# A change to a kernel

A Trainium2 kernel in Tile for eight cores. Each change is traced through the code before it is run; then its result is given, and at the end why.

## The reference

~~~python
import numpy as np
import jax
import jax.numpy as jnp
def _softmax(x, axis=-1):
    return jax.nn.softmax(x, axis=axis)
def _gelu(x):
    return jax.nn.gelu(x, approximate=True)
def _silu(x):
    return jax.nn.silu(x)
def _sigmoid(x):
    return jax.nn.sigmoid(x)
def _layernorm(x, axis=-1, eps=1e-05):
    m = jnp.mean(x, axis=axis, keepdims=True)
    v = jnp.var(x, axis=axis, keepdims=True)
    return (x - m) / jnp.sqrt(v + eps)
def _scatter_add(tgt, idx, src, axis=0):
    return tgt.at[idx].add(src)
def _segment_sum(src, seg, n):
    return jax.ops.segment_sum(src, seg, n)
kernel_name = 'mk_adaln_ffn_d1_seqx_r4_71960d'
def setup_float32(seed: int=0):
    np.random.seed(seed)
    _w = jnp.asarray
    def _rec_inputs():
        import jax
        import jax.numpy as jnp
        _rk = jax.random.key(0)
        x = -0.000125 + 0.9999 * jax.random.normal(jax.random.fold_in(_rk, 1), (64, 64, 1024), jnp.float32)
        _lenS = 64 - jax.random.randint(jax.random.fold_in(_rk, 7), (64,), 0, max(1, 64 // 4) + 1, jnp.int32)
        _lenS2 = 64 - jax.random.randint(jax.random.fold_in(_rk, 8), (64,), 0, max(1, 64 // 4) + 1, jnp.int32)
        cond_128 = 0.0061147 + 1.02565 * jax.random.normal(jax.random.fold_in(_rk, 11), (64, 128), jnp.float32)
        fside_S_0 = -0.022604 + 0.987366 * jax.random.normal(jax.random.fold_in(_rk, 12), (64,), jnp.float32)
        return (x, cond_128, fside_S_0)
    x, cond_128, fside_S_0 = _rec_inputs()
    def _L0_cond_setup():
        import jax, jax.numpy as jnp
        import numpy as np
        from jax import lax
        N, C_IN, L = (32, 64, 1024)
        C_OUT, K, GROUPS = (64, 9, 4)
        C_DIM, PAD, STRIDE = (128, 4, 1)
        key = jax.random.key(0)
        k1, k2, k3, k4, k5 = jax.random.split(key, 5)
        x = jax.random.normal(k1, (N, C_IN, L), dtype=jnp.float32)
        c = jax.random.normal(k2, (N, C_DIM), dtype=jnp.float32)
        weight = jax.random.normal(k3, (C_OUT, C_IN // GROUPS, K), dtype=jnp.float32)
        c_weight = jax.random.normal(k4, (C_OUT, C_DIM), dtype=jnp.float32)
        bias = jax.random.normal(k5, (C_OUT,), dtype=jnp.float32)
        return {'x': x, 'c': c, 'weight': weight, 'c_weight': c_weight, 'bias': bias}
    _L0_cond_all = _L0_cond_setup()
    _L0_cond_in = {k: v for k, v in _L0_cond_all.items() if k in ('weight', 'c_weight')}
    del _L0_cond_all
    def _L0_ffn_setup():
        import jax, jax.numpy as jnp
        import numpy as np
        C_CLAMP = 0.5
        EPS = 1e-06
        key = jax.random.key(0)
        ks = jax.random.split(key, 6)
        B_, S, D, O, R, E = (4, 512, 1024, 1024, 16, 8)
        x = jax.random.normal(ks[0], (B_, S, D), dtype=jnp.float32)
        W = jax.random.normal(ks[1], (O, D), dtype=jnp.float32) * (1.0 / np.sqrt(D))
        b = jax.random.normal(ks[2], (O,), dtype=jnp.float32) * 0.01
        A = jax.random.normal(ks[3], (E, D, R), dtype=jnp.float32) * (1.0 / np.sqrt(D))
        Bm = jax.random.normal(ks[4], (E, R, O), dtype=jnp.float32) * (1.0 / np.sqrt(R))
        p_scores = jax.random.uniform(ks[5], (E,), dtype=jnp.float32)
        return {'x': x, 'W': W, 'b': b, 'A': A, 'B': Bm, 'p_scores': p_scores}
    _L0_ffn_all = _L0_ffn_setup()
    _L0_ffn_in = {k: v for k, v in _L0_ffn_all.items() if k in ('W', 'b', 'A', 'B', 'p_scores')}
    del _L0_ffn_all
    return {'x': x, 'cond_128': cond_128, 'fside_S_0': fside_S_0, 'L0_cond_weight': _L0_cond_in['weight'], 'L0_cond_c_weight': _L0_cond_in['c_weight'], 'L0_ffn_W': _L0_ffn_in['W'], 'L0_ffn_b': _L0_ffn_in['b'], 'L0_ffn_A': _L0_ffn_in['A'], 'L0_ffn_B': _L0_ffn_in['B'], 'L0_ffn_p_scores': _L0_ffn_in['p_scores']}
def reference_float32(x, cond_128, fside_S_0, L0_cond_weight, L0_cond_c_weight, L0_ffn_W, L0_ffn_b, L0_ffn_A, L0_ffn_B, L0_ffn_p_scores):
    import jax
    import jax.numpy as jnp
    def _L0_cond_ref(x, c, weight, c_weight, bias):
        import jax, jax.numpy as jnp
        import numpy as np
        from jax import lax
        N, C_IN, L = (32, 64, 1024)
        C_OUT, K, GROUPS = (64, 9, 4)
        C_DIM, PAD, STRIDE = (128, 4, 1)
        out = lax.conv_general_dilated(x, weight, window_strides=(STRIDE,), padding=[(PAD, PAD)], dimension_numbers=('NCH', 'OIH', 'NCH'), feature_group_count=GROUPS)
        ctx = jnp.einsum('nd,od->no', c, c_weight)
        out = out + ctx[:, :, None] + bias[None, :, None]
        return out
    def _L0_ffn_ref(x, W, b, A, B, p_scores):
        import jax, jax.numpy as jnp
        import numpy as np
        C_CLAMP = 0.5
        EPS = 1e-06
        z = jnp.einsum('bsd,od->bso', x, W) + b
        u = jnp.einsum('bsd,edr->ebsr', x, A)
        m = jnp.einsum('ebsr,ero,e->bso', u, B, p_scores)
        norm_z = jnp.linalg.norm(z, axis=-1, keepdims=True)
        norm_m = jnp.linalg.norm(m, axis=-1, keepdims=True)
        gamma = jnp.minimum(C_CLAMP * norm_z / (norm_m + EPS), 1.0)
        return z + gamma * m
    x = x + _L0_ffn_ref(_L0_cond_ref(x, cond_128, L0_cond_weight, L0_cond_c_weight, fside_S_0), L0_ffn_W, L0_ffn_b, L0_ffn_A, L0_ffn_B, L0_ffn_p_scores)
    return x
_drawn_inputs = setup_float32
def setup_float32(seed=0):
    import zlib
    import numpy as np
    out = dict(_drawn_inputs(seed))
    spreads = {}
    factors = {'L0_ffn_b': 64.0}
    for name, (base, spread) in spreads.items():
        noise = np.random.default_rng([zlib.crc32(name.encode()), seed]).standard_normal(out[name].shape)
        drawn = base * np.exp(spread * noise) if base else spread * noise
        out[name] = jnp.asarray(drawn.astype(out[name].dtype))
    for name, factor in factors.items():
        out[name] = (out[name] * factor).astype(out[name].dtype)
    return out
def setup_inputs():
    return {k: jnp.asarray(v).astype(jnp.bfloat16) for k, v in setup_float32(0).items()}
def reference(**inputs):
    out = reference_float32(**{k: v.astype(jnp.float32) for k, v in inputs.items()})
    return jax.tree.map(lambda v: v.astype(jnp.bfloat16), out)
~~~

## The kernel

This version passes the check below.

~~~python
from concourse import mybir
from concourse.libnrt import (
    PhysicalAddress,
    get_dma_mask_from_physical,
    logical_to_physical_core_id,
)
F32 = mybir.dt.float32
BF16 = mybir.dt.bfloat16
ACT = mybir.ActivationFunctionType
ALU = mybir.AluOpType
P = 128
NB = 8
NT = 4
NP = 8
D = 1024
GV = (0, 1)
SENDERS = ((1, 2, 3), (4, 5, 6, 7))
def input_shard_spec():
    return {
        "x": (("core_a", "core_b", "hbm"), None, None),
        "cond_128": (("core_a", "core_b", "hbm"), None),
    }
def kernel(tc, ins, outs):
    nc = tc.nc
    x, cond = ins["x"], ins["cond_128"]
    bias, cw, ccw = ins["fside_S_0"], ins["L0_cond_weight"], ins["L0_cond_c_weight"]
    W, bf, A, Bm, ps = (ins["L0_ffn_" + k] for k in ("W", "b", "A", "B", "p_scores"))
    x, cond, bias, cw, ccw, W, bf, A, Bm, ps = (
        h[tuple(slice(None) for _ in h.shape)] for h in (x, cond, bias, cw, ccw, W, bf, A, Bm, ps)
    )
    out_rows = outs[0][:, :, :].rearrange("n c l -> (n c) l").rearrange("(r t p) j -> t p r j", r=8, t=NT)
    with (
        tc.tile_pool(name="const", bufs=1) as cp,
        tc.tile_pool(name="work", bufs=2) as wp,
        tc.psum_pool(name="psb", bufs=1) as pb,
        tc.psum_pool(name="pss", bufs=2) as psm,
        tc.manual_schedule(),
    ):
        recv = [cp.tile([P, 7, D], BF16, name=f"recv{t}") for t in range(NT)]
        K = [[pb.tile([P, 512], F32, name=f"K{i}{j}", tag=f"K{i}{j}") for j in range(2)] for i in range(3)]
        w_nat = cp.tile([64, 16, 9], BF16, name="w_nat")
        nc.sync.dma_start(out=w_nat[:], in_=cw)
        warm = cp.tile([P, 512], BF16, name="warm")
        nc.vector.memset(warm[:], 0.0)
        act_warm = cp.tile([1, 8], F32, name="act_warm")
        nc.vector.memset(act_warm[:], 1.0)
        nc.scalar.activation(act_warm[:], act_warm[:], ACT.Sqrt)
        ident = cp.tile([P, P], BF16, name="ident")
        nc.gpsimd.memset(ident[:], 0.0)
        mask = cp.tile([64, 2, 4], BF16, name="mask")
        nc.gpsimd.memset(mask[:], 1.0)
        nc.gpsimd.affine_select(
            out=ident[:], in_=ident[:], compare_op=ALU.not_equal, fill=1.0,
            base=0, pattern=[[-1, P]], channel_multiplier=1,
        )
        nc.gpsimd.affine_select(
            out=mask[:], in_=mask[:], compare_op=ALU.is_ge, fill=0.0,
            base=0, pattern=[[0, 2], [-16, 4]], channel_multiplier=1,
        )
        nc.gpsimd.affine_select(
            out=mask[:], in_=mask[:], compare_op=ALU.is_ge, fill=0.0,
            base=15, pattern=[[0, 2], [16, 4]], channel_multiplier=-1,
        )
        cond_sb = cp.tile([NB, 128], BF16, name="cond_sb")
        nc.gpsimd.dma_start(out=cond_sb[:], in_=cond)
        ccw_sb = cp.tile([64, 128], BF16, name="ccw_sb")
        nc.gpsimd.dma_start(out=ccw_sb[:], in_=ccw)
        bias_sb = cp.tile([1, 64], BF16, name="bias_sb")
        nc.gpsimd.dma_start(out=bias_sb[:], in_=bias.unsqueeze(0))
        x_pad = [cp.tile([P, D + 8], BF16, name=f"x{t}") for t in range(NT)]
        for t in range(NT):
            nc.gpsimd.memset(x_pad[t][:, 0:4], 0.0)
            nc.gpsimd.memset(x_pad[t][:, D + 4 : D + 8], 0.0)
        ones = cp.tile([P, P], BF16, name="ones")
        nc.gpsimd.memset(ones[:], 1.0)
        with tc.collective(
            replica_groups=[list(range(8))], shared_outs=[r[:] for r in recv], sems=2 * NT
        ) as cc:
            def load_x(t):
                nc.sync.dma_start(
                    out=x_pad[t][:, 4 : D + 4],
                    in_=x[2 * t : 2 * t + 2].rearrange("n c l -> (n c) l"),
                )
            wd, wn = {}, {}
            def load_w(g):
                j0 = 256 * g
                if g in GV:
                    wd[g] = cp.tile([P, 8, 256], BF16, name=f"wd{g}")
                    for q in range(4):
                        nc.sync.dma_start(
                            out=wd[g][32 * q : 32 * q + 32],
                            in_=W[j0 : j0 + 256, 256 * q : 256 * q + 256].rearrange(
                                "(m i) l -> i m l", i=32
                            ),
                        )
                else:
                    wn[g] = cp.tile([P, 2, D], BF16, name=f"wn{g}")
                    for k in range(2):
                        nc.sync.dma_start(
                            out=wn[g][:, k], in_=W[j0 + k * P : j0 + (k + 1) * P, :]
                        )
            load_x(0)
            load_w(2)
            load_w(0)
            a_nat = cp.tile([P, 8, NP * 16], BF16, name="a_nat")
            nc.sync.dma_start(out=a_nat[:], in_=A.rearrange("e (b p) r -> b e (p r)", p=NP))
            load_x(1)
            load_w(1)
            b_sb = cp.tile([P, D], BF16, name="b_sb")
            nc.sync.dma_start(out=b_sb[:], in_=Bm.rearrange("e r o -> (e r) o"))
            load_w(3)
            load_x(2)
            load_x(3)
            ps_sb = cp.tile([P, 1], BF16, name="ps_sb")
            nc.gpsimd.dma_start(out=ps_sb[:], in_=ps.unsqueeze(1).to_broadcast([8, 16]).unsqueeze(2))
            bf_sb = cp.tile([P, 512], BF16, name="bf_sb")
            for j in range(2):
                nc.gpsimd.dma_start(
                    out=bf_sb[32 * j : 32 * j + 1, :], in_=bf[j * 512 : (j + 1) * 512].unsqueeze(0)
                )
            for _ in range(7):
                nc.tensor.matmul(K[0][0][:], lhsT=warm[:, 0:P], rhs=warm[:], start=True, stop=True)
            E = cp.tile([64, 9, 8, 16], BF16, name="E")
            v_ps = psm.tile([P, 9, 64], BF16, name="v_ps", tag="sm")
            V = cp.tile([P, 9, 64], BF16, name="V")
            for k0 in range(0, 9, 3):
                nc.vector.tensor_tensor(
                    out=E[:, k0 : k0 + 3],
                    in0=w_nat[:, :, k0 : k0 + 3].rearrange("o c k -> o k c").unsqueeze(2).to_broadcast([64, 3, 8, 16]),
                    in1=mask[:].rearrange("o a g -> o (a g)").unsqueeze(1).unsqueeze(3).to_broadcast([64, 3, 8, 16]),
                    op=ALU.mult,
                )
            for r in range(9):
                nc.tensor.transpose(
                    v_ps[:, 8 - r, :], E[:, r].rearrange("o n c -> o (n c)"), ident[0:64, 0:64]
                )
            nc.vector.tensor_copy(out=V[:], in_=v_ps[:])
            ps_f = cp.tile([P, 1], F32, name="ps_f")
            ctxb = cp.tile([P, NB, 64], F32, name="ctxb")
            cT = cp.tile([P, 72], BF16, name="cT")
            condb = cp.tile([P, NB, P], BF16, name="condb")
            def ctx_t():
                c_ps = psm.tile([P, 72], BF16, name="c_ps", tag="sm")
                nc.tensor.transpose(c_ps[:, 0:8], cond_sb[:], ident[0:8, 0:8])
                nc.tensor.transpose(c_ps[:, 8:72], ccw_sb[:], ident[0:64, 0:64])
                nc.scalar.copy(out=cT[:], in_=c_ps[:])
                nc.gpsimd.tensor_copy(out=condb[:], in_=cT[:, 0:8].unsqueeze(2).to_broadcast([P, NB, P]))
            def ctx_m():
                ctx_ps = psm.tile([P, NB, 64], F32, name="ctx_ps", tag="sm")
                for n in range(NB):
                    nc.tensor.matmul(
                        ctx_ps[:, n], lhsT=condb[:, n], rhs=cT[:, 8:72], start=n == 0, stop=False,
                        skip_group_check=True,
                    )
                nc.tensor.matmul(
                    ctx_ps[:], lhsT=ones[0:1, :], rhs=bias_sb[:].unsqueeze(1).to_broadcast([1, NB, 64]),
                    start=False, stop=True, skip_group_check=True,
                )
                nc.scalar.copy(out=ctxb[:], in_=ctx_ps[:])
            yT = [cp.tile([P, NP, P], BF16, name=f"yT{t}") for t in range(NT)]
            order = [7] + [i for i in range(16) if i not in (7, 8)] + [8]
            def conv_mm(t, cps):
                for i, s in enumerate(order):
                    p0, p1 = max(0, s - 8), min(7, s)
                    r0, npz = 8 - s + p0, p1 - p0 + 1
                    for q in range(4):
                        n2, h = q // 2, q % 2
                        rows = slice(32 * q, 32 * q + 32)
                        nc.tensor.matmul(
                            cps[n2][h][:, p0 * 32 : (p1 + 1) * 32],
                            lhsT=x_pad[t][rows, s : s + 8 * 127 + 1 : 8],
                            rhs=V[rows, r0 : r0 + npz, h * 32 : h * 32 + 32],
                            start=i == 0, stop=i == 15, tile_position=(32 * q, 0),
                            skip_group_check=True,
                        )
            def conv_evac(t, cps):
                for q in range(4):
                    n2, h = q // 2, q % 2
                    o = n2 * 64 + h * 32
                    nc.vector.tensor_tensor(
                        out=yT[t][:, :, o : o + 32],
                        in0=cps[n2][h][:, 0:256].rearrange("b (p o) -> b p o", p=NP),
                        in1=ctxb[:, 2 * t + n2, h * 32 : h * 32 + 32].unsqueeze(1).to_broadcast([P, NP, 32]),
                        op=ALU.add,
                    )
            a_sb = cp.tile([P, NP, 8, 16], BF16, name="a_sb")
            wT = [cp.tile([P, NP, 256], BF16, name=f"wT{g}") for g in range(4)]
            def w_dve(g, k):
                nc.vector.transpose(
                    out=wT[g][:, :, k * P : (k + 1) * P].rearrange("b p (m i) -> b m p i", i=32),
                    in_=wd[g][:, 4 * k : 4 * k + 4].rearrange("q m (a p) -> q m p a", p=NP),
                )
            def w_pe(g, k):
                w_ps = psm.tile([P, NP, P], BF16, name="w_ps", tag="sm")
                for p in range(NP):
                    nc.tensor.transpose(w_ps[:, p], wn[g][:, k, p::8], ident[:])
                nc.scalar.copy(out=wT[g][:, :, k * P : (k + 1) * P], in_=w_ps[:])
            def bias_mm(z_ps):
                for j in range(2):
                    nc.tensor.matmul(
                        z_ps[j][:], lhsT=ones[32 * j : 32 * j + 1, :], rhs=bf_sb[32 * j : 32 * j + 1, :],
                        start=True, stop=False, tile_position=(32 * j, 0), skip_group_check=True,
                    )
            def z_mm(t, z_ps, g, c0, cn):
                o = (g % 2) * 256 + c0
                for p in range(NP):
                    nc.tensor.matmul(
                        z_ps[g // 2][:, o : o + cn], lhsT=yT[t][:, p],
                        rhs=wT[g][:, p, c0 : c0 + cn],
                        start=False, stop=p == NP - 1, skip_group_check=True,
                    )
            uT = [None] * NT
            def u_mm(t):
                u_ps = psm.tile([P, P], F32, name="u_ps", tag="sm")
                for p in range(NP):
                    nc.tensor.matmul(
                        u_ps[:], lhsT=a_sb[:, p].rearrange("b e r -> b (e r)"), rhs=yT[t][:, p],
                        start=p == 0, stop=p == NP - 1,
                    )
                uT[t] = wp.tile([P, P], BF16, name="uT")
                nc.scalar.activation(uT[t][:], u_ps[:], ACT.Copy, scale=ps_f[:])
            st = [cp.tile([P, 8], F32, name=f"st{t}") for t in range(NT)]
            def m_mm(t, m_ps):
                for j in range(2):
                    nc.tensor.matmul(
                        m_ps[j][:], lhsT=uT[t][:], rhs=b_sb[:, j * 512 : (j + 1) * 512],
                        start=True, stop=True,
                    )
                s = st[t]
                for j in range(2):
                    junk = wp.tile([P, 512], BF16, name="junk")
                    nc.scalar.activation(junk[:], m_ps[j][:], ACT.Square, accum_out=s[:, j : j + 1])
                nc.scalar.activation(s[:, 2:3], s[:, 1:2], ACT.Sqrt, bias=s[:, 0:1])
                nc.vector.tensor_scalar(
                    out=s[:, 3:4], in0=s[:, 2:3], scalar1=1e-6, scalar2=2.0, op0=ALU.add, op1=ALU.mult,
                )
                nc.vector.reciprocal(s[:, 3:4], s[:, 3:4])
            zx = [None] * NT
            def z_half(t, z_ps, j):
                js = slice(j * 512, (j + 1) * 512)
                if j == 0:
                    zx[t] = wp.tile([P, D], F32, name="zx")
                junk = wp.tile([P, 512], BF16, name="junkz")
                nc.scalar.activation(junk[:], z_ps[j][:], ACT.Square, accum_out=st[t][:, 4 + j : 5 + j])
                nc.vector.tensor_tensor(
                    out=zx[t][:, js], in0=z_ps[j][:], in1=x_pad[t][:, 4 + j * 512 : 516 + j * 512],
                    op=ALU.add,
                )
            o_sb = [cp.tile([P, D], BF16, name=f"o{t}") for t in range(NT)]
            def fin(t, m_ps):
                s = st[t]
                nc.scalar.activation(s[:, 6:7], s[:, 5:6], ACT.Sqrt, bias=s[:, 4:5])
                nc.vector.tensor_scalar(
                    out=s[:, 7:8], in0=s[:, 6:7], scalar1=s[:, 3:4], scalar2=1.0,
                    op0=ALU.mult, op1=ALU.min,
                )
                for j in range(2):
                    js = slice(j * 512, (j + 1) * 512)
                    nc.vector.scalar_tensor_tensor(
                        out=o_sb[t][:, js], in0=m_ps[j][:], scalar=s[:, 7:8], in1=zx[t][:, js],
                        op0=ALU.mult, op1=ALU.add,
                    )
                send(tc, cc, t, recv[t], o_sb[t], out_rows[t])
            ctx_t()
            w_pe(2, 0)
            ctx_m()
            w_pe(2, 1)
            nc.gpsimd.tensor_copy(out=ps_f[:], in_=ps_sb[:])
            nc.gpsimd.tensor_copy(out=a_sb[:], in_=a_nat[:].rearrange("b e (p r) -> b p e r", p=NP))
            conv_mm(0, (K[1], K[2]))
            w_dve(0, 0)
            conv_evac(0, (K[1], K[2]))
            w_dve(0, 1)
            bias_mm(K[0])
            z_mm(0, K[0], 2, 0, 256)
            z_mm(0, K[0], 0, 0, 128)
            u_mm(0)
            z_mm(0, K[0], 0, 128, 128)
            conv_mm(1, (K[1], K[2]))
            w_dve(1, 0)
            w_dve(1, 1)
            conv_evac(1, (K[1], K[2]))
            w_pe(3, 0)
            z_mm(0, K[0], 1, 0, 256)
            m_mm(0, K[1])
            w_pe(3, 1)
            z_half(0, K[0], 0)
            z_mm(0, K[0], 3, 0, 128)
            u_mm(1)
            z_mm(0, K[0], 3, 128, 128)
            z_half(0, K[0], 1)
            fin(0, K[1])
            a, b, c = 2, 0, 1
            for t in range(1, NT):
                z_ps, cps = K[a], (K[b], K[c])
                bias_mm(z_ps)
                z_mm(t, z_ps, 0, 0, 256)
                z_mm(t, z_ps, 1, 0, 256)
                z_half(t, z_ps, 0)
                if t + 1 < NT:
                    conv_mm(t + 1, cps)
                    conv_evac(t + 1, cps)
                z_mm(t, z_ps, 2, 0, 256)
                m_mm(t, cps[0])
                if t + 1 < NT:
                    u_mm(t + 1)
                z_mm(t, z_ps, 3, 0, 256)
                z_half(t, z_ps, 1)
                fin(t, cps[0])
                a, b, c = c, a, b
def send(tc, cc, t, recv, o_sb, out_rows):
    nc = tc.nc
    for arm in tc.SwitchCoreId([mybir.EngineType.Pool, mybir.EngineType.SP], n=256):
        rank = arm.logical % 8
        base = arm.logical - rank
        node = arm.node_id_4
        root = logical_to_physical_core_id(base, node, trn_type="TRN2")
        if rank == 0:
            if t == 0:
                cc.wait_entry_barrier(synchronizes=[recv[:]])
            nc.sync.dma_start(out=out_rows[:, 0, :], in_=o_sb[:])
            for i, ranks in enumerate(SENDERS):
                inc = 0
                for r in ranks:
                    ph = logical_to_physical_core_id(base + r, node, trn_type="TRN2")
                    inc += bin(get_dma_mask_from_physical(ph, root)).count("1")
                a, b = ranks[0], ranks[-1] + 1
                cc.wait_inc(cc.sems[2 * t + i], inc, acquire=[recv[:, a - 1 : b - 1, :]])
                nc.sync.dma_start(out=out_rows[:, a:b, :], in_=recv[:, a - 1 : b - 1, :])
        else:
            pa = PhysicalAddress.from_phys(root, node_id=node)
            i = [i for i, ranks in enumerate(SENDERS) if rank in ranks][0]
            cc.remote_dma(
                recv[:, rank - 1, :], o_sb[:], remote_sem=cc.sems[2 * t + i], pid=pa.pnc,
                routing_id=pa.rid, dma_engine_mask=get_dma_mask_from_physical(arm.pa.phys, root),
            )
~~~

## The check

Each version is built for the chip and then run in the instruction-level simulator with its race detector on. The run must end, and the outputs must be finite and agree with the reference within bounds. A version can fail by a data race, a semaphore race, a deadlock, NaN or inf, wrong values, a read of memory that it has not written, or a refusal by the build. The simulator fills memory that was never written with NaN and refuses most reads of bytes that still belong to an earlier tile. Tile gives a tile its slot at its first write; tiles of one tag take their slots in the order in which the code first writes them, while other ready work may be reordered; a deadlock over slots is found when the kernel is built.

## Change 1, to the kernel above

~~~diff
--- before.py
+++ after.py
@@ -13,8 +13,8 @@
 NT = 4
 NP = 8
 D = 1024
-GV = (0, 1)
-SENDERS = ((1, 2, 3), (4, 5, 6, 7))
+GV = (0, 1, 2)
+PIECES = ((0, 512), (512, 1024))
 def input_shard_spec():
     return {
         "x": (("core_a", "core_b", "hbm"), None, None),
@@ -40,6 +40,10 @@
         K = [[pb.tile([P, 512], F32, name=f"K{i}{j}", tag=f"K{i}{j}") for j in range(2)] for i in range(3)]
         w_nat = cp.tile([64, 16, 9], BF16, name="w_nat")
         nc.sync.dma_start(out=w_nat[:], in_=cw)
+        cond_sb = cp.tile([NB, 128], BF16, name="cond_sb")
+        nc.scalar.dma_start(out=cond_sb[:], in_=cond)
+        ccw_sb = cp.tile([64, 128], BF16, name="ccw_sb")
+        nc.scalar.dma_start(out=ccw_sb[:], in_=ccw)
         warm = cp.tile([P, 512], BF16, name="warm")
         nc.vector.memset(warm[:], 0.0)
         act_warm = cp.tile([1, 8], F32, name="act_warm")
@@ -61,12 +65,10 @@
             out=mask[:], in_=mask[:], compare_op=ALU.is_ge, fill=0.0,
             base=15, pattern=[[0, 2], [16, 4]], channel_multiplier=-1,
         )
-        cond_sb = cp.tile([NB, 128], BF16, name="cond_sb")
-        nc.gpsimd.dma_start(out=cond_sb[:], in_=cond)
-        ccw_sb = cp.tile([64, 128], BF16, name="ccw_sb")
-        nc.gpsimd.dma_start(out=ccw_sb[:], in_=ccw)
         bias_sb = cp.tile([1, 64], BF16, name="bias_sb")
         nc.gpsimd.dma_start(out=bias_sb[:], in_=bias.unsqueeze(0))
+        ps_sb = cp.tile([P, 1], BF16, name="ps_sb")
+        nc.gpsimd.dma_start(out=ps_sb[:], in_=ps.unsqueeze(1).to_broadcast([8, 16]).unsqueeze(2))
         x_pad = [cp.tile([P, D + 8], BF16, name=f"x{t}") for t in range(NT)]
         for t in range(NT):
             nc.gpsimd.memset(x_pad[t][:, 0:4], 0.0)
@@ -74,7 +76,7 @@
         ones = cp.tile([P, P], BF16, name="ones")
         nc.gpsimd.memset(ones[:], 1.0)
         with tc.collective(
-            replica_groups=[list(range(8))], shared_outs=[r[:] for r in recv], sems=2 * NT
+            replica_groups=[list(range(8))], shared_outs=[r[:] for r in recv], sems=len(PIECES) * NT
         ) as cc:
             def load_x(t):
                 nc.sync.dma_start(
@@ -100,26 +102,28 @@
                             out=wn[g][:, k], in_=W[j0 + k * P : j0 + (k + 1) * P, :]
                         )
             load_x(0)
-            load_w(2)
             load_w(0)
+            load_w(3)
+            load_w(1)
             a_nat = cp.tile([P, 8, NP * 16], BF16, name="a_nat")
             nc.sync.dma_start(out=a_nat[:], in_=A.rearrange("e (b p) r -> b e (p r)", p=NP))
             load_x(1)
-            load_w(1)
+            load_w(2)
             b_sb = cp.tile([P, D], BF16, name="b_sb")
             nc.sync.dma_start(out=b_sb[:], in_=Bm.rearrange("e r o -> (e r) o"))
-            load_w(3)
+            bf_bc = cp.tile([P, D], BF16, name="bf_bc")
+            nc.sync.dma_start(out=bf_bc[:], in_=bf.unsqueeze(0).to_broadcast([P, D]))
             load_x(2)
             load_x(3)
-            ps_sb = cp.tile([P, 1], BF16, name="ps_sb")
-            nc.gpsimd.dma_start(out=ps_sb[:], in_=ps.unsqueeze(1).to_broadcast([8, 16]).unsqueeze(2))
-            bf_sb = cp.tile([P, 512], BF16, name="bf_sb")
-            for j in range(2):
-                nc.gpsimd.dma_start(
-                    out=bf_sb[32 * j : 32 * j + 1, :], in_=bf[j * 512 : (j + 1) * 512].unsqueeze(0)
-                )
             for _ in range(7):
                 nc.tensor.matmul(K[0][0][:], lhsT=warm[:, 0:P], rhs=warm[:], start=True, stop=True)
+            cT = cp.tile([P, 72], BF16, name="cT")
+            condb = cp.tile([P, NB, P], BF16, name="condb")
+            c_ps = psm.tile([P, 72], BF16, name="c_ps", tag="sm")
+            nc.tensor.transpose(c_ps[:, 0:8], cond_sb[:], ident[0:8, 0:8])
+            nc.tensor.transpose(c_ps[:, 8:72], ccw_sb[:], ident[0:64, 0:64])
+            nc.scalar.copy(out=cT[:], in_=c_ps[:])
+            nc.gpsimd.tensor_copy(out=condb[:], in_=cT[:, 0:8].unsqueeze(2).to_broadcast([P, NB, P]))
             E = cp.tile([64, 9, 8, 16], BF16, name="E")
             v_ps = psm.tile([P, 9, 64], BF16, name="v_ps", tag="sm")
             V = cp.tile([P, 9, 64], BF16, name="V")
@@ -137,14 +141,6 @@
             nc.vector.tensor_copy(out=V[:], in_=v_ps[:])
             ps_f = cp.tile([P, 1], F32, name="ps_f")
             ctxb = cp.tile([P, NB, 64], F32, name="ctxb")
-            cT = cp.tile([P, 72], BF16, name="cT")
-            condb = cp.tile([P, NB, P], BF16, name="condb")
-            def ctx_t():
-                c_ps = psm.tile([P, 72], BF16, name="c_ps", tag="sm")
-                nc.tensor.transpose(c_ps[:, 0:8], cond_sb[:], ident[0:8, 0:8])
-                nc.tensor.transpose(c_ps[:, 8:72], ccw_sb[:], ident[0:64, 0:64])
-                nc.scalar.copy(out=cT[:], in_=c_ps[:])
-                nc.gpsimd.tensor_copy(out=condb[:], in_=cT[:, 0:8].unsqueeze(2).to_broadcast([P, NB, P]))
             def ctx_m():
                 ctx_ps = psm.tile([P, NB, 64], F32, name="ctx_ps", tag="sm")
                 for n in range(NB):
@@ -195,19 +191,13 @@
                 for p in range(NP):
                     nc.tensor.transpose(w_ps[:, p], wn[g][:, k, p::8], ident[:])
                 nc.scalar.copy(out=wT[g][:, :, k * P : (k + 1) * P], in_=w_ps[:])
-            def bias_mm(z_ps):
-                for j in range(2):
-                    nc.tensor.matmul(
-                        z_ps[j][:], lhsT=ones[32 * j : 32 * j + 1, :], rhs=bf_sb[32 * j : 32 * j + 1, :],
-                        start=True, stop=False, tile_position=(32 * j, 0), skip_group_check=True,
-                    )
             def z_mm(t, z_ps, g, c0, cn):
                 o = (g % 2) * 256 + c0
                 for p in range(NP):
                     nc.tensor.matmul(
                         z_ps[g // 2][:, o : o + cn], lhsT=yT[t][:, p],
                         rhs=wT[g][:, p, c0 : c0 + cn],
-                        start=False, stop=p == NP - 1, skip_group_check=True,
+                        start=p == 0, stop=p == NP - 1, skip_group_check=True,
                     )
             uT = [None] * NT
             def u_mm(t):
@@ -235,15 +225,17 @@
                     out=s[:, 3:4], in0=s[:, 2:3], scalar1=1e-6, scalar2=2.0, op0=ALU.add, op1=ALU.mult,
                 )
                 nc.vector.reciprocal(s[:, 3:4], s[:, 3:4])
-            zx = [None] * NT
+            zx, zb = {}, {}
             def z_half(t, z_ps, j):
                 js = slice(j * 512, (j + 1) * 512)
-                if j == 0:
-                    zx[t] = wp.tile([P, D], F32, name="zx")
+                zb[t, j] = wp.tile([P, 512], F32, name=f"zb{j}")
+                zx[t, j] = wp.tile([P, 512], F32, name=f"zx{j}")
+                nc.vector.tensor_tensor(out=zb[t, j][:], in0=z_ps[j][:], in1=bf_bc[:, js], op=ALU.add)
                 junk = wp.tile([P, 512], BF16, name="junkz")
-                nc.scalar.activation(junk[:], z_ps[j][:], ACT.Square, accum_out=st[t][:, 4 + j : 5 + j])
-                nc.vector.tensor_tensor(
-                    out=zx[t][:, js], in0=z_ps[j][:], in1=x_pad[t][:, 4 + j * 512 : 516 + j * 512],
+                nc.scalar.activation(junk[:], zb[t, j][:], ACT.Square, accum_out=st[t][:, 4 + j : 5 + j])
+                eng = nc.vector if j else nc.gpsimd
+                eng.tensor_tensor(
+                    out=zx[t, j][:], in0=zb[t, j][:], in1=x_pad[t][:, 4 + j * 512 : 516 + j * 512],
                     op=ALU.add,
                 )
             o_sb = [cp.tile([P, D], BF16, name=f"o{t}") for t in range(NT)]
@@ -257,43 +249,39 @@
                 for j in range(2):
                     js = slice(j * 512, (j + 1) * 512)
                     nc.vector.scalar_tensor_tensor(
-                        out=o_sb[t][:, js], in0=m_ps[j][:], scalar=s[:, 7:8], in1=zx[t][:, js],
+                        out=o_sb[t][:, js], in0=m_ps[j][:], scalar=s[:, 7:8], in1=zx[t, j][:],
                         op0=ALU.mult, op1=ALU.add,
                     )
                 send(tc, cc, t, recv[t], o_sb[t], out_rows[t])
-            ctx_t()
-            w_pe(2, 0)
-            ctx_m()
-            w_pe(2, 1)
             nc.gpsimd.tensor_copy(out=ps_f[:], in_=ps_sb[:])
             nc.gpsimd.tensor_copy(out=a_sb[:], in_=a_nat[:].rearrange("b e (p r) -> b p e r", p=NP))
             conv_mm(0, (K[1], K[2]))
             w_dve(0, 0)
+            ctx_m()
+            w_pe(3, 0)
+            w_dve(0, 1)
+            w_pe(3, 1)
             conv_evac(0, (K[1], K[2]))
-            w_dve(0, 1)
-            bias_mm(K[0])
-            z_mm(0, K[0], 2, 0, 256)
-            z_mm(0, K[0], 0, 0, 128)
-            u_mm(0)
-            z_mm(0, K[0], 0, 128, 128)
-            conv_mm(1, (K[1], K[2]))
+            z_mm(0, K[0], 0, 0, 256)
+            z_mm(0, K[0], 3, 0, 256)
             w_dve(1, 0)
             w_dve(1, 1)
+            conv_mm(1, (K[1], K[2]))
+            w_dve(2, 0)
             conv_evac(1, (K[1], K[2]))
-            w_pe(3, 0)
+            w_dve(2, 1)
             z_mm(0, K[0], 1, 0, 256)
+            u_mm(0)
             m_mm(0, K[1])
-            w_pe(3, 1)
             z_half(0, K[0], 0)
-            z_mm(0, K[0], 3, 0, 128)
+            z_mm(0, K[0], 2, 0, 128)
             u_mm(1)
-            z_mm(0, K[0], 3, 128, 128)
+            z_mm(0, K[0], 2, 128, 128)
             z_half(0, K[0], 1)
             fin(0, K[1])
             a, b, c = 2, 0, 1
             for t in range(1, NT):
                 z_ps, cps = K[a], (K[b], K[c])
-                bias_mm(z_ps)
                 z_mm(t, z_ps, 0, 0, 256)
                 z_mm(t, z_ps, 1, 0, 256)
                 z_half(t, z_ps, 0)
@@ -316,21 +304,21 @@
         node = arm.node_id_4
         root = logical_to_physical_core_id(base, node, trn_type="TRN2")
         if rank == 0:
+            inc = 0
+            for r in range(1, 8):
+                ph = logical_to_physical_core_id(base + r, node, trn_type="TRN2")
+                inc += bin(get_dma_mask_from_physical(ph, root)).count("1")
             if t == 0:
                 cc.wait_entry_barrier(synchronizes=[recv[:]])
             nc.sync.dma_start(out=out_rows[:, 0, :], in_=o_sb[:])
-            for i, ranks in enumerate(SENDERS):
-                inc = 0
-                for r in ranks:
-                    ph = logical_to_physical_core_id(base + r, node, trn_type="TRN2")
-                    inc += bin(get_dma_mask_from_physical(ph, root)).count("1")
-                a, b = ranks[0], ranks[-1] + 1
-                cc.wait_inc(cc.sems[2 * t + i], inc, acquire=[recv[:, a - 1 : b - 1, :]])
-                nc.sync.dma_start(out=out_rows[:, a:b, :], in_=recv[:, a - 1 : b - 1, :])
+            for i, (a, b) in enumerate(PIECES):
+                cc.wait_inc(cc.sems[len(PIECES) * t + i], inc, acquire=[recv[:, :, a:b]])
+                nc.sync.dma_start(out=out_rows[:, 1:8, a:b], in_=recv[:, :, a:b])
         else:
             pa = PhysicalAddress.from_phys(root, node_id=node)
-            i = [i for i, ranks in enumerate(SENDERS) if rank in ranks][0]
-            cc.remote_dma(
-                recv[:, rank - 1, :], o_sb[:], remote_sem=cc.sems[2 * t + i], pid=pa.pnc,
-                routing_id=pa.rid, dma_engine_mask=get_dma_mask_from_physical(arm.pa.phys, root),
-            )
+            for i, (a, b) in enumerate(PIECES):
+                cc.remote_dma(
+                    recv[:, rank - 1, a:b], o_sb[:, a:b], remote_sem=cc.sems[len(PIECES) * t + i],
+                    pid=pa.pnc, routing_id=pa.rid,
+                    dma_engine_mask=get_dma_mask_from_physical(arm.pa.phys, root),
+                )
~~~

### Trace

1. Hunks in order.
 - Constants: `GV` gains 2, and `SENDERS` gives way to column `PIECES`.
 - `cond_sb` and `ccw_sb` loads move to the scalar queue; `ps_sb` moves earlier on gpsimd.
 - `sems=len(PIECES) * NT`.
 - Weight loads are reordered, and `bf_bc` [128, 1024] replaces `bf_sb`.
 - The body of `ctx_t` is inlined before `E`, so tag `sm` is now written in the order c_ps, v_ps, ctx_ps, w_ps, w_ps, u_ps.
 - `bias_mm` goes, and `z_mm` gets `start=p == 0`.
 - `z_half` adds `zb0/zb1` and `zx0/zx1`, with one add on gpsimd. `fin` reads `zx[t, j]`.
 - The t=0 schedule is reordered.
 - `send` splits columns instead of senders.

2. Weights. `load_w(0)`, `load_w(1)` and `load_w(2)` fill `wd`; `load_w(3)` fills `wn[3]`. The calls are `w_dve` for (0,·), (1,·), (2,·) and `w_pe(3,·)`, so every dictionary key exists. Group 2 loads rows 512 to 767 in four 32-partition pieces, the same shape as group 0. Each `wT[g]` gets both 128-column halves before its first `z_mm`: `w_dve(0,1)` and `w_pe(3,1)` come before `z_mm(0, K[0], 0, ...)`, `w_dve(1,1)` before group 1, and `w_dve(2,1)` before group 2.

3. Does `start=p == 0` destroy a neighbour in the same bank? Groups 0 and 1 share K[0][0]; groups 3 and 2 share K[0][1]. At t=0, the eight matmuls of group 0 fill columns 0:256, then group 3 fills K01 256:512. Group 1 starts in K00 at 256:512 and clears the bank's bits. The Trainium skill's PSUM page says `first_mm` clears the bits and not the data, and harm comes only to a group still open. Group 0 issued its p=7 matmul earlier on the same PE queue, and matmuls complete in program order, so nothing accumulates into 0:256 afterwards. Group 2 comes as 0:128, then `u_mm(1)` in another bank, then 128:256; each is a closed run of eight.

4. Are all 512 columns written before `z_half` reads them? K00: 0:256 and 256:512, yes. K01: 256:512 from group 3, then 0:128 and 128:256, yes, before `z_half(0, K[0], 1)`. In the loop, groups 0 and 1 come before `z_half(t, z_ps, 0)`, and groups 2 and 3 before j=1. The warm matmul's zeros in K00 are overwritten by a start matmul.

5. Removing `bias_mm` removes a full-bank write that waited for earlier readers. Which readers remain? For t=1, z_ps is K[2]; `conv_evac(1)` read its columns 0:256. The first `z_mm` into each half writes 0:256 and so meets that write-after-read; 256:512 follows on PE in order. For t=2, z_ps is K[1]; columns 256:512 were last read by `fin(0)`, but `conv_mm(2)` already had to wait for `fin(0)` on 0:256, and PE is in order after that. For t=3, z_ps is K[0]: `fin(1)`, then `conv_mm(3)`, then `conv_evac(3)`, the same chain. No reader is left unordered.

6. Slots of `sm`, two banks beside the six K banks, eight in all. c_ps takes slot 0 and v_ps slot 1. ctx_ps needs c_ps freed by `nc.scalar.copy(out=cT[:]...`, which depends only on the two transposes. The first w_ps needs the V copy, which `conv_mm(0)` needs anyway. The second w_ps needs the `ctxb` copy. u_ps(0) needs the first w_ps copy. Could the queues cross? PE: c_ps, v_ps, conv, ctx, w, w. ACT: cT, ctxb, wT, wT. DVE: E, V, w_dve(0,0), w_dve(0,1), evac(0). Pool: condb, ps_f, a_sb. Every edge points backward in code order, so no cycle forms.

7. First reads of moved names: `ident` is made on gpsimd before the c_ps transposes. `cond_sb` and `ccw_sb` are written by their scalar DMAs. `condb` is written on Pool from `cT` before `ctx_m`. `ones` and `bias_sb` are still written and still used there. `ps_sb` is loaded before `ps_f`.

8. `z_half`. `zb` = PSUM z plus `bf_bc` on DVE, with one PSUM input. Square now reads `zb`, so the norm includes the bias, as the reference's `z` does. Then `zx = zb + x`. Is the gpsimd operand legal? For j=0 it reads `zb` and `x_pad` and writes `zx`, all in SBUF; the rule that GpSimd cannot touch PSUM is kept. `fin` adds gamma·m to `zx[t, j]`, giving x + z + gamma·m. `bf.unsqueeze(0).to_broadcast([P, D])` is a source broadcast, which DMA permits, and column d holds bias d on every partition.

9. Work slots: zb0, zb1, zx0, zx1 are 2 KiB each with two buffers, 16 KiB against the old 8 KiB for `zx`. The four `recv` tiles are 56 KiB per partition, the weights about 32 KiB, and the rest smaller; the sum is far below 208 KiB. `zx[2, 0]` needs `fin(0)`, which precedes it in code; even one shared tag would hold.

10. Could Pool's new work deadlock with `send`? Pool runs the `zx[t+1, 0]` add after the arms of `send(t)`. On rank 0 a wait there depends on the other ranks' sends of the same t. Those ranks have no printed wait on rank 0's later work, so the wait is only delay.

11. Semaphores: `sems` is 8, indices 2t+i run 0 to 7, each waited once. Each of the seven senders issues one `remote_dma` per index, so a semaphore receives the popcounts of all seven masks. `inc` is that sum over `range(1, 8)`. Previously each index received one DMA per rank of its subset, so a DMA's contribution is the same unit. Piece 0 and piece 1 use separate semaphores, so neither can fill the other's count.

12. Data: the sender writes `recv[:, rank - 1, a:b]`; the wait acquires `recv[:, :, a:b]`; the store reads exactly that into `out_rows[:, 1:8, a:b]`, [128, 7, 512] on both sides. Slot rank−1 lands at row r=rank. Both o_sb halves are written by `fin` before `send`. The entry barrier remains ahead of the first wait; the internals of the collective are not printed, and no change bears on them.

13. Weighing: the riskiest change is two accumulation groups with their own start in one bank. It is closed by the loop in `z_mm`, which ends each group's eight matmuls before the next group's start in that bank. The column-split semaphores balance with `for r in range(1, 8)`. No fault was found, so the version is expected to pass.

Verdict before the run: it passes the check (chance of passing: 90 in 100).

### Result

The version passed the check.

## Why change 1 passed

A near version gave wrong values:

~~~text
AssertionError: relative error 5.591236e-01 > 2e-2
assert 0.5591235823965801 < 0.02
~~~

From that version to this one (the hunks that bear on the fault; 10 others are left out):

~~~diff
--- before.py
+++ after.py
@@ -14,6 +14,6 @@
 NP = 8
 D = 1024
-GV = (0, 1)
-SENDERS = ((1, 2, 3), (4, 5, 6, 7))
+GV = (0, 1, 2)
+PIECES = ((0, 512), (512, 1024))
 def input_shard_spec():
     return {
@@ -317,20 +305,20 @@
         root = logical_to_physical_core_id(base, node, trn_type="TRN2")
         if rank == 0:
+            inc = 0
+            for r in range(1, 8):
+                ph = logical_to_physical_core_id(base + r, node, trn_type="TRN2")
+                inc += bin(get_dma_mask_from_physical(ph, root)).count("1")
             if t == 0:
                 cc.wait_entry_barrier(synchronizes=[recv[:]])
             nc.sync.dma_start(out=out_rows[:, 0, :], in_=o_sb[:])
-            for i, ranks in enumerate([(1,),(4,)] if t == 3 else [(1,2,3),(4,)] if t==2 else [(1,),(4,5,6,7)] if t==1 else SENDERS):
-                inc = 0
-                for r in ranks:
-                    ph = logical_to_physical_core_id(base + r, node, trn_type="TRN2")
-                    inc += bin(get_dma_mask_from_physical(ph, root)).count("1")
-                a, b = ranks[0], ranks[-1] + 1
-                cc.wait_inc(cc.sems[2 * t + i], inc, acquire=[recv[:, a - 1 : b - 1, :]])
-                nc.sync.dma_start(out=out_rows[:, a:b, :], in_=recv[:, a - 1 : b - 1, :])
-        elif rank in {3:(1,4),2:(1,2,3,4),1:(1,4,5,6,7),0:range(8)}[t]:
+            for i, (a, b) in enumerate(PIECES):
+                cc.wait_inc(cc.sems[len(PIECES) * t + i], inc, acquire=[recv[:, :, a:b]])
+                nc.sync.dma_start(out=out_rows[:, 1:8, a:b], in_=recv[:, :, a:b])
+        else:
             pa = PhysicalAddress.from_phys(root, node_id=node)
-            i = [i for i, ranks in enumerate(SENDERS) if rank in ranks][0]
-            cc.remote_dma(
-                recv[:, rank - 1, :], o_sb[:], remote_sem=cc.sems[2 * t + i], pid=pa.pnc,
-                routing_id=pa.rid, dma_engine_mask=get_dma_mask_from_physical(arm.pa.phys, root),
-            )
+            for i, (a, b) in enumerate(PIECES):
+                cc.remote_dma(
+                    recv[:, rank - 1, a:b], o_sb[:, a:b], remote_sem=cc.sems[len(PIECES) * t + i],
+                    pid=pa.pnc, routing_id=pa.rid,
+                    dma_engine_mask=get_dma_mask_from_physical(arm.pa.phys, root),
+                )
~~~

The place to check is `send`: every one of the 32 row blocks (8 ranks by 4 values of `t`) must be stored by rank 0, and those of ranks 1 to 7 must first be sent to it. In the passing version every non-zero rank falls into `else:` and sends both column pieces of `o_sb`. Rank 0 counts `for r in range(1, 8)`, acquires `recv[:, :, a:b]` and stores that into `out_rows[:, 1:8, a:b]`. `PIECES` covers 0 to 1024, and `out_rows[:, 0, :]` covers rank 0.

The near version's run shows what this prevents. Its `elif rank in {3:(1,4),2:(1,2,3,4),1:(1,4,5,6,7),0:range(8)}[t]` lets only some ranks send, and rank 0's list is cut to match, so each wait still balances. Missing blocks are ranks 2, 3 at t=1; 5, 6, 7 at t=2; 2, 3, 5, 6, 7 at t=3: ten of 32.

If those blocks stay zero and all blocks have about equal norm, the relative error is sqrt(10/32) = 0.5590; the message prints 0.5591. The zeros are inferred from that match and from the finite values. The match leaves almost no error for the other differing lines. The rule comes from the code: a row block that no DMA names keeps what it held.

On a chip. No chip run of this version is shown, and a pass in the simulator leaves that open.

The trace in hindsight. Steps 11 and 12 decided it: seven senders per semaphore, and a store that covers rows 1 to 7 in both pieces. The pass also agrees with steps 3 to 5 on the bank groups.

Step 10 is false: "On rank 0 a wait there depends on the other ranks' sends". `cc.wait_inc` by default executes nothing and holds no engine, inside an arm too; rank 0's later accesses to the acquired `recv` slices wait, here the store.

Step 9, "even one shared tag would hold", is true of a tag shared by the two `zx` tiles. With all four names in one tag of two buffers, `zx[t, 1]` would need the slot of `zx[t, 0]`, which `fin(t)` reads, and `manual_schedule` puts `fin(t)` after it on DVE (not run).

Step 12 left the collective's unprinted internals open; the pass settles them for the simulator only.

To carry over. When a gather to one core is re-split, list every (sender, step, column) block and check that some core sends it and the root stores it; balanced semaphore counts do not show that all blocks are covered.
